# A change to a kernel

A Trainium2 kernel in raw Bass. Each change is traced through the code before it is run; then its result is given, and at the end why.

## The inputs

The reference program's inputs, by name, type and shape:

~~~text
L0_attn_inputs: float32 [8, 512, 256]
L0_attn_W_qkv: float32 [256, 4096]
L0_attn_W_out: float32 [2048, 256]
L0_ffn_alpha: float32 []
L0_ffn_w_gate: float32 [256, 8]
L0_ffn_b_gate: float32 [8]
L0_ffn_W1m: float32 [256, 1024]
L0_ffn_b1m: float32 [1024]
L0_ffn_W2m: float32 [1024, 256]
L0_ffn_b2m: float32 [256]
L0_ffn_W1e: float32 [8, 256, 1024]
L0_ffn_b1e: float32 [8, 1024]
L0_ffn_W2e: float32 [8, 1024, 256]
L0_ffn_b2e: float32 [8, 256]
L1_attn_W_write: float32 [256, 256]
L1_attn_W_read: float32 [256, 256]
L1_attn_decay: float32 [4]
L1_attn_log_alpha: float32 [4]
L1_ffn_g1: float32 [256]
L1_ffn_g2: float32 [256]
L1_ffn_wq: float32 [256, 256]
L1_ffn_wk: float32 [256, 64]
L1_ffn_wv: float32 [256, 64]
L1_ffn_wo: float32 [256, 256]
L1_ffn_gate: float32 [256, 4]
L1_ffn_w1: float32 [4, 256, 768]
L1_ffn_w2: float32 [4, 768, 256]
L1_ffn_w3: float32 [4, 256, 768]
~~~

## The kernel

This version passes the check below. Parts that the changes do not touch are left out, as marked.

~~~python
from contextlib import ExitStack
import concourse.bass as bass
import numpy as np
from concourse import mybir
F32 = mybir.dt.float32
F32R = mybir.dt.float32r
U32 = mybir.dt.uint32
ALU = mybir.AluOpType
ACT = mybir.ActivationFunctionType
AX = mybir.AxisListType
ds = bass.ds
P = 128
B, S, D = 8, 512, 256
KT = D // P
TT = S // P
# ... lines 16 to 18 left out
KVH = 16
HD = 64
def hold(ctx, nc, spent=None):
    def sb(name, shape, dt=F32):
        return ctx.enter_context(nc.sbuf_tensor(name, shape, dt))
    def ps(name, shape=(P, 512)):
# ... lines 25 to 31 left out
def wait_alone(engine, semaphore, value, ticks):
    engine.wait_ge(semaphore, value)
    engine.sem_inc(ticks, 1)
# ... lines 35 to 39 left out
NF = 1 + TOP
LEAD = 6
def layernorm_phase(nc, x_dram, ident, xh, xl, xsum, acc, w_gate, b_gate, alpha, row_sb, coef_sb, spent):
    XR = 3
    with ExitStack() as ctx:
# ... lines 45 to 57 left out
        at = sb("gt_at", [B, 8], U32)
# ... lines 59 to 69 left out
        scaled = sem("ln_scaled")
        shifted = sem("ln_shifted")
        cleared = sem("ln_cleared")
        turned = sem("ln_turned")
# ... lines 74 to 77 left out
        exped = sem("gt_exped")
# ... lines 79 to 82 left out
        def _(sp):
            for n in range(B):
                if n >= XR:
                    sp.wait_ge(turned, n - XR + 1)
# ... lines 87 to 95 left out
        def _(pool):
            pool.memset(ident[:], 0.0).then_inc(id_done, 1)
# ... lines 98 to 108 left out
        def _(dve):
            dve.memset(eps[:], EPS_LN).then_inc(eps_done, 1)
            def spread(n):
# ... lines 112 to 115 left out
                if n >= 2:
                    dve.wait_ge(normed, (n - 1) * 2)
                    dve.wait_ge(scaled, (n - 1) * 2)
                for i in range(TT):
                    dve.bn_aggr(mv[n % 2][:, i, :], stats[:, i, :]).then_inc(var_done, 1)
            def invert(n):
                dve.wait_ge(std_done, n + 1)
                dve.reciprocal(rstd[n % 2][:], std[:]).then_inc(rstd_done, 1)
                dve.wait_ge(rstd_done, n + 1)
                dve.scalar_tensor_tensor(out=shift[n % 2][:], in0=mv[n % 2][:, 0:2, 0], scalar=-1.0, in1=rstd[n % 2][:, 0:2],
                                         op0=ALU.mult, op1=ALU.mult).then_inc(shifted, 1)
# ... lines 127 to 153 left out
            dve.wait_ge(exped, 1)
# ... lines 155 to 165 left out
        def _(act):
# ... lines 167 to 172 left out
            def scale(n):
                act.wait_ge(shifted, n + 1)
                for i in range(2):
                    x = x_in[n % XR][:, i, :]
                    act.activation(x, x, ACT.Identity, bias=shift[n % 2][:, i:i + 1], scale=rstd[n % 2][:, i:i + 1])\
                        .then_inc(scaled, 1)
# ... lines 179 to 181 left out
            for n in range(B):
                if n + 1 < B:
                    scale(n + 1)
                act.wait_ge(turned, n + 1)
# ... lines 186 to 191 left out
            act.activation(logits[:], logits[:], ACT.Exp, bias=tiny[:, 0:1], accum_out=tiny[:, 1:2])\
                .then_inc(exped, 1)
        @block.tensor
        def _(pe):
            pe.wait_ge(id_done, 2)
            for n in range(B):
                pe.wait_ge(normed, n * 2 + 2)
                pe.wait_ge(scaled, n * 2 + 2)
# ... lines 200 to 204 left out
                ins.then_inc(turned, 1)
# ... lines 206 to 210 left out
def network_phase(nc, x_dram, w1_all, w2_all, b1_all, b2_all, ident, rows, coef, w1_early, w2_early, early_loaded,
                  xh_dram, xl_dram, acc, x1_dram, spent):
    R = B * NF
    with ExitStack() as ctx:
# ... lines 215 to 253 left out
        pool_ticks, sp_ticks = sem("nw_pool_ticks"), sem("nw_sp_ticks")
# ... lines 255 to 258 left out
        def _(sp):
# ... lines 260 to 280 left out
            load_half(sp.value_load(rows[0:1, 0:1], min_val=0, max_val=E0), 0, 1)
# ... lines 282 to 316 left out
        def pieces(par, m):
            c = slice(m * P, m * P + P)
# ... lines 319 to 321 left out
        def _(pool):
# ... lines 323 to 338 left out
            with pool.Fori(0, B // 2) as pair:
                for bp in range(2):
                    for f in range(NF):
                        r = pair * (2 * NF) + (bp * NF + f)
                        par = (bp * NF + f) % 2
                        for m in range(MT):
                            U = r * MT + m
                            if m == MT - LEAD:
                                wait_alone(pool, raw_loaded[1 - par],
                                           (pair * NF + (bp * NF + f + 1) // 2) * 48 + 48, pool_ticks)
                                wait_alone(pool, unit_done, r * MT + SLOTS, pool_ticks)
                            split_high(U + (LEAD + 1), par if m < MT - LEAD else 1 - par, (m + LEAD) % MT)
        @block.scalar
        def _(act):
# ... lines 353 to 361 left out
            with act.Fori(0, B // 2) as pair:
                for bp in range(2):
                    b = pair * 2 + bp
                    for f in range(NF):
                        par = (bp * NF + f) % 2
                        for m in range(MT):
# ... lines 368 to 378 left out
                            act.activation(hh[:, slot, :], hidden[:, slot, :], ACT.Copy,
                                           scale=coef_now[:, par:par + 1]).then_inc(h_high, 1)
# ... lines 381 to 384 left out
        def _(dve):
# ... lines 386 to 399 left out
            def mix(b, b_before):
                dve.wait_ge(gated, b + 1)
                for k in range(KT):
                    ins = dve.tensor_tensor(zT[:, k, :], zT[:, k, :], acc[:, k, ds(b_before * S, S)], ALU.mult)
# ... lines 404 to 451 left out
        def _(pe):
            pe.sem_inc(unit_done, SLOTS)
            def hidden_sums(U, pair, c):
# ... lines 455 to 459 left out
                w = slice(m * P, m * P + P)
# ... lines 461 to 465 left out
            def output_sums(U, c):
# ... lines 467 to 473 left out
                for k in range(KT):
                    w = slice(k * P, k * P + P)
# ... lines 476 to 480 left out
            def turn(b, half):
                if half == 0:
                    pe.wait_ge(mixed, b + 1)
                else:
                    pe.wait_ge(added, b * 2 + 1)
                for i in range(2):
                    for k in range(KT):
                        at = (2 * half + i) * P
                        ins = pe.transpose(z_ps[:, i * D + k * P:i * D + k * P + P], zT[:, k, at:at + P], ident[:])
                ins.then_inc(z_turned, 1)
            hidden_sums(0, 0, 0)
            hidden_sums(1, 0, 1)
            with pe.Fori(0, B // 2) as pair:
                for c in range(2 * NF * MT):
# ... lines 495 to 497 left out
                    if c % (NF * MT) in (4, 6):
                        turn(pair * 2 + c // (NF * MT), (c % (NF * MT) - 4) // 2)
            turn(B, 0)
            turn(B, 1)
def head_attention_phase(nc, w_heads, wo_heads, slopes, ident, xh, xl, acc, xh_dram, xl_dram, row_sb, coef_sb,
                         rows_dram, coef_dram, rows, coef, w1_all, w2_all, w1_early, w2_early, early_loaded, spent):
    with ExitStack() as ctx:
        sb, ps, sem = hold(ctx, nc, spent)
        rel = sb("at_rel", [P, S])
        slope_sb = sb("at_slope", [P, 2 * KVH])
# ... lines 508 to 512 left out
        qst = [sb(f"at_q{i}", [P, 2, S], F32R) for i in range(2)]
        k_twice = [sb(f"at_k_twice{i}", [P, 2, S], F32R) for i in range(2)]
        k_parts = sb("at_k_parts", [P, 2, S], F32R)
        vT = sb("at_vT", [P, S])
        v = [sb(f"at_v{i}", [P, TT, HD]) for i in range(2)]
        p_sb = sb("at_p", [P, 2 * TT, S])
        pT = [sb(f"at_pT{i}", [P, 2, TT, S]) for i in range(2)]
        nmax = sb("at_nmax", [P, 2 * TT])
        total = sb("at_total", [P, 2 * TT])
        recip = sb("at_recip", [P, 2 * TT])
        oh = [sb(f"at_oh{i}", [P, S], F32R) for i in range(2)]
        ol = [sb(f"at_ol{i}", [P, S], F32R) for i in range(2)]
        s_ps = [ps(f"at_s_ps{i}") for i in range(2)]
        t_ps = [ps(f"at_t_ps{i}") for i in range(2)]
        o_ps = ps("at_o_ps")
        m_ps = [ps(f"at_m_ps{i}") for i in range(3)]
# ... lines 529 to 533 left out
        k_copied = [sem("at_k_copied0"), sem("at_k_copied1")]
        consts = sem("at_consts")
        w_split = sem("at_w_split")
        wo_split = sem("at_wo_split")
        w_chain = sem("at_w_chain")
        scaled = sem("at_scaled")
        proj = sem("at_proj")
        scored = sem("at_scored")
        turned = sem("at_turned")
        summed = sem("at_summed")
        q_high = sem("at_q_high")
        vT_out = sem("at_vT_out")
        exped = sem("at_exped")
        o_high = sem("at_o_high")
        odd_out = sem("at_odd_out")
        even_out = sem("at_even_out")
        biased = sem("at_biased")
        masked = sem("at_masked")
        recips = sem("at_recips")
        proj_out = sem("at_proj_out")
        o_low = sem("at_o_low")
# ... lines 555 to 575 stand in the diff
            sp.dma_start(slope_sb[:], slopes).then_inc(slope_loaded, 16)
            for i in range(2):
                sp.dma_start(w_raw[i][:], w_heads[i]).then_inc(w_loaded[i], 16)
                sp.dma_start(wo_raw[i][:], wo_heads[i]).then_inc(w_loaded[i], 16)
            def copy_k(count, par):
                sp.wait_ge(proj_out, count)
                for half in range(2):
                    sp.dma_start(k_twice[par][HD * half:HD * half + HD, :, :].bitcast(F32), k_parts[0:HD, :, :].bitcast(F32))\
                        .then_inc(k_copied[par], 16)
            sp.dma_start(rows_dram, row_sb[:]).then_inc(gate_out, 16)
            sp.dma_start(coef_dram, coef_sb[:]).then_inc(gate_out, 16)
            copy_k(1, 0)
            copy_k(4, 1)
            sp.wait_ge(gate_out, 32)
            sp.dma_start(rows[:], rows_dram.rearrange("(a b) f -> a (b f)", a=1)).then_inc(gate_back, 16)
# ... lines 591 to 593 left out
            row = sp.value_load(rows[0:1, 0:1], min_val=0, max_val=E0)
# ... lines 595 to 597 left out
            with sp.Fori(0, KVH // 2) as jj:
                for jp in range(2):
                    j = jj * 2 + jp
                    with sp.Fori(0, PAIRS) as pair:
                        for par in range(2):
                            copy_k(kv_count(j * B + pair * 2 + (par + 2)), par)
                    to, half = ((xh_dram, xh), (xl_dram, xl))[jp]
                    sp.dma_start(to[:, :, ds(jj * S, S)], half[:, :, ds(jj * S, S)].bitcast(F32)).then_inc(spilled, 16)
                    sp.wait_ge(w_split, j + 1)
                    sp.wait_ge(wo_split, j + 1)
                    sp.dma_start(w_raw[jp][:], w_heads[ds((j + 2) % KVH, 1)].rearrange("a p k n -> p (a k) n"))\
                        .then_inc(w_loaded[jp], 16)
                    sp.dma_start(wo_raw[jp][:], wo_heads[ds((j + 2) % KVH, 1)].rearrange("a p n -> p (a n)"))\
                        .then_inc(w_loaded[jp], 16)
            sp.wait_ge(early_loaded, 32)
            sp.wait_ge(spilled, 32 * B)
            for i in range(2):
                sp.wait_ge(w_loaded[i], 32 * (KVH // 2 + 1))
                sp.wait_ge(k_copied[i], 32 * (KVH * B // 2 + 1))
        @block.gpsimd
        def _(pool):
            pool.iota(rel[:], [[-1, S]], base=S - P, channel_multiplier=1,
                      allow_small_or_imprecise_dtypes=True).then_inc(consts, 1)
            pool.wait_ge(consts, 1)
            pool.affine_select(out=rel[:], in_=rel[:], compare_op=ALU.is_ge, fill=BIG, base=S - P,
                               pattern=[[-1, S]], channel_multiplier=1).then_inc(consts, 1)
            def split(hi, lo, raw, n):
# ... lines 625 to 638 stand in the diff
            scale(0, 1)
            with pool.Fori(0, KVH // 2) as jj:
# ... lines 641 to 647 stand in the diff
                    with pool.Fori(1, PAIRS - 1) as pair:
                        for par in range(2):
                            body(j * B + pair * 2 + par)
                    pool.wait_ge(proj, j * (5 * B) + q_count(B - 1))
                    wait_alone(pool, w_loaded[1 - jp], (jj + jp) * 32 + 32, pool_ticks)
                    split(wh[:], wl[:], w_raw[1 - jp][:], j * 2 + 2).then_inc(w_split, 1)
                    body(j * B + (B - 2))
                    body(j * B + (B - 1))
        @block.scalar
        def _(act):
            def take_q(count, par):
                act.wait_ge(proj, count)
                act.activation(qst[par][:, 0, :], m_ps[1 - par][:], ACT.Copy, scale=-HD ** -0.5).then_inc(q_high, 1)
            def take_kv(count, par, half=None):
                act.wait_ge(proj, count)
                if half is not None:
                    act.wait_ge(k_copied[1 - par], half * 32 + 32)
# ... lines 665 to 677 stand in the diff
                act.activation(oh[par][:], o_ps[:], ACT.Copy).then_inc(o_high, 1)
            act.sem_inc(odd_out, 1)
# ... lines 680 to 703 stand in the diff
            dve.sem_inc(masked, 2)
            for tile in (woh, wol):
                dve.tensor_copy(tile[:], acc[:, 0, 0:D])
            dve.memset(v[1][:], 0.0)
            dve.memset(pT[1][:], 0.0).then_inc(zeroed, 1)
            dve.wait_ge(slope_loaded, 16)
            dve.wait_ge(consts, 2)
            def set_bias(j, first, count):
                for h in range(2):
                    at = h if first else ds((j * 2 + h) % (2 * KVH), 1)
                    slope = slope_sb[:, h:h + 1] if first else slope_sb[:, at]
                    dve.tensor_scalar(bias[:, h, :], rel[:], slope, None, ALU.mult).then_inc(biased, 1)
                dve.wait_ge(biased, count)
            def q_rest(n, par):
                dve.wait_ge(q_high, n + 1)
                dve.scalar_tensor_tensor(out=qst[par][:, 1, :], in0=m_ps[1 - par][:], scalar=-HD ** -0.5,
                                         in1=qst[par][:, 0, :].bitcast(F32), op0=ALU.mult, op1=ALU.subtract)\
                    .then_inc(proj_out, 1)
            def k_rest(n, par):
                dve.wait_ge(vT_out, n + 1)
                dve.tensor_tensor(k_parts[0:HD, 1, :], m_ps[par][0:HD, :], k_parts[0:HD, 0, :].bitcast(F32),
                                  ALU.subtract).then_inc(proj_out, 1)
            def values(count, par):
                dve.wait_ge(proj, count)
# ... lines 728 to 744 stand in the diff
                at = acc[:, m, ds(b * S, S)]
                dve.tensor_tensor(at, m_ps[2 if m else par][:], at, ALU.add).then_inc(proj_out, 1)
            def rest_o(n, par):
# ... lines 748 to 779 stand in the diff
            with dve.Fori(0, KVH) as j:
                with dve.Fori(0, PAIRS - 1) as pair:
                    for par in range(2):
# ... lines 783 to 854 stand in the diff
                    if k == TT - 1 and last is not None:
                        last()
                    for h in range(2):
                        ins = pe.matmul(o_ps[HD * h:HD * h + HD, k * P:S], v[par][:, k, :],
# ... lines 859 to 901 stand in the diff
                with pe.Fori(1, PAIRS - 1) as pair:
                    for par in range(2):
# ... lines 904 to 912 stand in the diff
EPS_RMS = 1.1920928955078125e-07
def recurrence_phase(nc, x1_dram, w_write, w_read, decay, log_alpha, ident, y, r1, s_dram):
    with ExitStack() as ctx:
        sb, ps, sem = hold(ctx, nc)
        x_in = [sb(f"rc_x{i}", [P, TT, D]) for i in range(2)]
        stats = sb("rc_stats", [P, TT, 6])
        mv = sb("rc_mv", [P, TT, 2])
        std = sb("rc_std", [P, 2, TT])
        rstd = sb("rc_rstd", [P, TT])
        squares = sb("rc_squares", [P, TT, D])
        sq_sum = sb("rc_sq_sum", [P, TT])
# ... lines 924 to 928 left out
        ahead = sb("rc_ahead", [P, S])
# ... lines 930 to 953 left out
        turned = sem("rc_turned")
        turn_out = sem("rc_turn_out")
# ... lines 956 to 994 left out
        def _(pool):
            pool.iota(ahead[:], [[1, S]], base=-1, channel_multiplier=-1,
# ... lines 997 to 1002 left out
        def _(act):
# ... lines 1004 to 1006 left out
            def rms(n):
# ... lines 1008 to 1014 left out
                act.activation(std[:, 1, :], sq_sum[:], ACT.Sqrt, scale=1.0 / D, bias=eps[:, 1:2]).then_inc(rms_done, 1)
            def take_turn(n, k):
                act.wait_ge(turned, KT * n + k + 1)
                act.activation(yT[n % 2][:, k, 1:S + 1], n_ps[k][:], ACT.Copy).then_inc(turn_out, 1)
# ... lines 1019 to 1026 left out
            act.activation(gam[:], gam[:], ACT.Exp, scale=-1.0).then_inc(act_chain, 1)
# ... lines 1028 to 1030 left out
            for h in range(RH):
                act.activation(factor[:, h, :], ahead[:], ACT.Exp, scale=gam[:, h:h + 1], bias=la[:, h:h + 1])\
# ... lines 1033 to 1054 left out
        def _(dve):
# ... lines 1056 to 1063 left out
            def norm(n):
                dve.wait_ge(std_done, n + 1)
                dve.reciprocal(rstd[:], std[:, 0, :]).then_inc(rstd_done, 1)
# ... lines 1067 to 1070 left out
            def invert_rms(n):
                dve.wait_ge(rms_done, n + 1)
                dve.reciprocal(r1[:, n * TT:n * TT + TT], std[:, 1, :]).then_inc(r1_done, 1)
# ... lines 1074 to 1091 left out
            dve.tensor_scalar(ahead[:], ahead[:], 0.0, None, ALU.max).then_inc(dve_chain, 1)
# ... lines 1093 to 1126 left out
        def _(pe):
            def turn(n, k):
                pe.wait_ge(normed, n * TT + TT)
                if n == 1:
                    pe.wait_ge(value_out, k + 1)
                if n >= 2:
                    pe.wait_ge(s_done, 2 * (n - 2) + k + 1)
                for i in range(TT):
                    ins = pe.transpose(n_ps[k][:, P * i:P * i + P], y[:, n * TT + i, P * k:P * k + P], ident[:])
                ins.then_inc(turned, 1)
            def values(n, half):
                pe.wait_ge(turn_out, KT * n + KT)
                for i in range(2):
                    for k in range(KT):
                        at = 1 + (2 * half + i) * P
                        ins = pe.matmul(n_ps[half][:, i * D:i * D + D], yT[n % 2][:, k, at:at + P], ww[:, k, :],
                                        start=(k == 0), stop=(k == KT - 1))
                ins.then_inc(valued, 1)
            def dots(n, g, t):
# ... lines 1146 to 1148 left out
                for h in range(2):
                    rows = slice(HD * h, HD * h + HD)
                    pe.matmul(d_ps[t % 2][h][:, 0:WIDTHS[t]], yT[n % 2][rows, g, P * t:P * t + P],
                              yT[n % 2][rows, g, 1 + P * t:1 + S], start=True, stop=True).then_inc(dotted, 1)
            def reads(n, g, i):
# ... lines 1154 to 1158 left out
                for h in range(2):
                    head = 2 * g + h
                    ins = pe.matmul(r_ps[g][HD * h:HD * h + HD, P * i:S], v[n % 2][:, i, HD * head:HD * head + HD],
# ... lines 1162 to 1177 left out
            for k in range(KT):
                turn(0, k)
            pe.wait_ge(w_loaded, 64)
            for half in range(2):
                values(0, half)
# ... lines 1183 to 1213 left out
QD = D // QH
KV1 = 4
REP = QH // KV1
# ... lines 1217 to 1219 left out
WIDTH = 2 * S + S // 2
# ... lines 1221 to 1226 left out
    m, block, half, h, r = np.ix_(range(2), range(2), range(2), range(4), range(QD // 2))
# ... lines 1228 to 1239 left out
def spread_tables():
    table = np.zeros((P, 2, 4, P), np.float32)
    for n in range(4):
        for r in range(P):
            e, c, d = r // 64, r % 64 // QD, r % QD
            if c < 3:
                first = 64 * ((n // 2 + c // 2) % 2)
# ... lines 1247 to 1249 left out
def attention_phase(nc, w_proj, w_out, g1, ropes, spreads, ident, y, r1, recip_dram):
    with ExitStack() as ctx:
# ... lines 1252 to 1269 left out
        pT = [sb(f"aa_pT{i}", [P, REP, WIDTH]) for i in range(2)]
# ... lines 1271 to 1277 left out
        recip = sb("aa_recip", [P, QD])
        late = sb("aa_late", [P, P], F32R)
# ... lines 1280 to 1283 left out
        m_ps = [ps(f"aa_m_ps{i}") for i in range(2)]
# ... lines 1285 to 1298 left out
        scored = sem("aa_scored")
        masked = sem("aa_masked")
# ... lines 1301 to 1303 left out
        exped = sem("aa_exped")
# ... lines 1305 to 1313 left out
        GROUPS = B * KV1
# ... lines 1315 to 1345 left out
        def _(sp):
# ... lines 1347 to 1349 left out
            sp.dma_start(pT[1][:].rearrange("p h c -> p (h c)")[:, 0:2 * S], spreads.rearrange("p a b c -> p (a b c)")).then_inc(tables_loaded, 16)
# ... lines 1351 to 1378 left out
            def spread_out(G):
                pair, low = G // 2, 64 * (G % 2)
                sp.wait_ge(inverted, G + 1)
                sp.dma_start(recip_dram[G % 2].rearrange("h (j c) -> (h j) c", c=QD), recip[:]).then_inc(recip_out, 16)
# ... lines 1383 to 1411 left out
        def _(pool):
# ... lines 1413 to 1416 left out
            pool.memset(pT[0][:, :, 0:S], 0.0).then_inc(cleared, 1)
# ... lines 1418 to 1422 left out
            for i in range(2):
                for e in range(2):
                    pool.wait_ge(cleared, 2 * i + e + 1)
                    other = slice(64 - 64 * e, P - 64 * e)
                    pool.tensor_copy(k_all[i][other, e, :, :], pT[0][other, :, 0:S]).then_inc(cleared, 1)
# ... lines 1428 to 1461 left out
        def _(act):
            def exps(n, s, piece):
                done = (n * STEPS1 + s) * PIECES + piece
                N = S if piece < 2 else S // 2
                if s % REP == 0 and piece == 0 and group_of(n, s) >= 2:
                    act.wait_ge(weighed, group_of(n, s) - 1)
                act.wait_ge(pieced, done + 1)
                act.activation(pT[group_of(n, s) % 2][:, s % REP, piece * S:piece * S + N], b_ps[done % 3][:, 0:N], ACT.Exp, scale=-1.0)\
                    .then_inc(exped, 1)
# ... lines 1471 to 1476 left out
            def take_q(n, i):
                act.wait_ge(made, made_by(n, f"p{i}"))
                act.activation(q_all[n % 2][:, i, :], bank_of(n, f"p{i}")[:], ACT.Copy).then_inc(act_out, 1)
            def take_x(n, k):
                act.wait_ge(made, made_by(n, f"x{k}"))
                act.activation(xrT[:, k, :], bank_of(n, f"x{k}")[:], ACT.Copy, scale=g1_sb[:, k:k + 1]).then_inc(act_out, 1)
# ... lines 1483 to 1490 left out
            def take_o(G):
                act.wait_ge(weighed, G + 1)
                if G > 0:
                    act.wait_ge(packed, 16 * REP * G)
                    act.wait_ge(totals_in, 16 * G)
                act.activation(o_sb[:], o_ps[:], ACT.Copy).then_inc(o_out, 1)
# ... lines 1497 to 1510 left out
            late = None
            for n in range(B):
                for s in range(STEPS1):
# ... lines 1514 to 1519 left out
                    late = side_job(n, s, 1)
# ... lines 1521 to 1524 left out
        def _(dve):
# ... lines 1526 to 1531 left out
            def take_k(n):
                dve.wait_ge(made, made_by(n, "kk"))
                bank = bank_of(n, "kk")
                dve.tensor_tensor(turn1[low, 2, :], bank[low, :], rope[low, 2, :], ALU.mult)
                dve.tensor_tensor(turn2[low, 2, :], bank[high, :], rope[high, 2, :], ALU.mult).then_inc(dve_out, 1)
# ... lines 1537 to 1547 left out
            def mask(G, h, i):
                done = (G * REP + h) * TT + i
                N = (i + 1) * P
                dve.wait_ge(scored, done + 1)
                dve.tensor_tensor_reduce(out=a_ps[i % 2][:, 0:N], in0=a_ps[i % 2][:, 0:N], in1=hidden[:, S - N:S], scale=1.0,
                                         scalar=BIG, op0=ALU.add, op1=ALU.min, accum_out=nmax[:, G % 2, i, h:h + 1])\
                    .then_inc(masked, 1)
            def part(G):
                dve.wait_ge(masked, (G + 1) * REP * TT)
# ... lines 1557 to 1563 left out
            def invert(G):
                dve.wait_ge(totals_in, 16 * (G + 1))
                if G > 0:
                    dve.wait_ge(recip_out, 16 * G)
                dve.reciprocal(recip[:], totals[:]).then_inc(inverted, 1)
# ... lines 1569 to 1589 left out
            dve.tensor_copy(spread[:].rearrange("p a b c -> p (a b c)"), pT[1][:].rearrange("p h c -> p (h c)")[:, 0:2 * S]).then_inc(set_up, 1)
            for i in range(2):
                dve.tensor_copy(twice[:, i, :], ident[:]).then_inc(set_up, 1)
# ... lines 1593 to 1595 left out
            dve.tensor_copy(late[:], hidden[:, S - P:S]).then_inc(set_up, 1)
# ... lines 1597 to 1634 left out
        def _(pe):
            def bank_free(n, name):
                i = PLACE[n, name] - 2
                if i >= 0:
                    pe.wait_ge(act_out if BY_ACT[i] else dve_out, out_by(i))
# ... lines 1640 to 1645 left out
            def project(n, name):
                if name == "kk":
                    pe.wait_ge(act_out, out_by(PLACE[n, "x1"]))
                bank_free(n, name)
                for k in range(KT):
                    ins = pe.matmul(bank_of(n, name)[:], wp[:, k, PROJ[name]:PROJ[name] + P], xrT[:, k, :],
                                    start=(k == 0), stop=(k == KT - 1))
                ins.then_inc(made, 1)
# ... lines 1654 to 1678 left out
            def project_out(n, half):
                pe.wait_ge(normed, 2 * n + 2)
                bank_free(n, f"out{half}")
                for i in range(2):
                    at = (2 * half + i) * P
                    for pair in range(2):
                        ins = pe.matmul(bank_of(n, f"out{half}")[:, i * D:i * D + D], oT[:, pair, at:at + P], wo[:, pair, :],
                                        start=(pair == 0), stop=(pair == 1))
                ins.then_inc(made, 1)
            def score(G, h, i):
                n, g = divmod(G, KV1)
                head = g * REP + h
                N = (i + 1) * P
                done = (G * REP + h) * TT + i
                if h == 0 and i == 0:
                    pe.wait_ge(act_out, out_by(max(PLACE[n, f"k{g}"], PLACE[n, f"p{2 * g}"])))
                if h == 2 and i == 0:
                    pe.wait_ge(act_out, out_by(PLACE[n, f"p{2 * g + 1}"]))
                if done >= 2:
                    pe.wait_ge(masked, done - 1)
                pe.matmul(a_ps[i % 2][:, 0:N], q_all[n % 2][:, head // 2, N - P:N], k_all[n % 2][:, head % 2, g, 0:N],
                          start=True, stop=True).then_inc(scored, 1)
            def piece(n, s, part):
# ... lines 1702 to 1713 left out
                N = len(blocks) * P
                pe.matmul(b_ps[done % 3][:, 0:N], late[:], twice[:].rearrange("p a q -> p (a q)")[:, 0:N],
                          start=False, stop=True).then_inc(pieced, 1)
            def weigh(G, k):
                n, g = divmod(G, KV1)
                if k == 0:
                    pe.wait_ge(exped, REP * PIECES * (G + 1))
                    if G > 0:
                        pe.wait_ge(o_out, G)
                for h in range(REP):
                    ins = pe.matmul(o_ps[VP * h:VP * h + VP, k * P:S], v[n % 2][:, k, g, :],
                                    pT[G % 2][:, h, BLOCK_AT[k]:BLOCK_AT[k] + S - k * P], start=(k == 0), stop=(k == TT - 1))
                if k == TT - 1:
                    ins.then_inc(weighed, 1)
# ... lines 1728 to 1766 left out
            for n in range(B):
                for s in range(STEPS1):
                    G, h = group_of(n, s), s % REP
                    ahead = G + 2 < GROUPS
# ... lines 1771 to 1800 left out
TILES = (CH * T + E1 * (S - 1)) // S
# ... lines 1802 to 1824 left out
        at = t * TT + i
        pool.indirect_dma_start(xg[:, i, :], None, rows_dram, bass.IndirectOffsetOnAxis(places[:, at:at + 1], 0))\
            .then_inc(got, 16)
def routing_phase(nc, g2, gate, tables, ident, y, w1, w3, w2, w13_raw, w2_raw, w_loaded, owner, places, shares, xg, got,
# ... lines 1829 to 1831 left out
    with ExitStack() as ctx:
# ... lines 1833 to 1851 left out
        late = sb("rt_late", [1, TILES, E1 - 1])
        first = sb("rt_first", [1, TILES])
# ... lines 1854 to 1873 left out
        turned = sem("rt_turned")
# ... lines 1875 to 1878 left out
        exped = sem("rt_exped")
# ... lines 1880 to 1888 left out
        dve_ticks = sem("rt_dve_ticks")
# ... lines 1890 to 2056 left out
        def _(pe):
            def turn(b, par):
                pe.wait_ge(normed, b * TT + TT)
                for k in range(KT):
                    for i in range(TT):
                        ins = pe.transpose(y_ps[par][k][:, P * i:P * i + P], yr[:, b * TT + i, P * k:P * k + P], ident[:])
                ins.then_inc(turned, 1)
# ... lines 2064 to 2092 left out
def expert_phase(nc, w1, w3, w2, g2, w13_raw, w2_raw, w_loaded, ident, y, owner, places, shares, xg, got, rows_dram,
                 acc_dram, x1_dram, s_dram, out_dram):
    with ExitStack() as ctx:
# ... lines 2096 to 2114 left out
        turned = sem("ex_turned")
# ... lines 2116 to 2187 left out
        def _(act):
# ... lines 2189 to 2200 left out
            def take_out(t):
# ... lines 2202 to 2204 left out
                for i in range(2):
                    act.activation(o_sb[t % 2][:, i, :], o_ps[0][:, i * D:i * D + D], ACT.Copy,
                                   scale=shares[:, t * TT + i:t * TT + i + 1]).then_inc(taken_a, 1)
# ... lines 2208 to 2284 left out
        def _(pe):
# ... lines 2286 to 2305 left out
            def output_sums(t, m):
# ... lines 2307 to 2311 left out
                for i in range(TT):
                    bank = o_ps[i // 2][:, i % 2 * D:i % 2 * D + D]
# ... lines 2314 to 2328 left out
def recurrent_kernel(nc, x, w_heads, wo_heads, slopes, w_gate, b_gate, alpha, w1_all, w2_all, b1_all, b2_all, w_write,
# ... lines 2330 to 2339 left out
    with ExitStack() as whole:
        sb, _, _ = hold(whole, nc)
        ident = sb("ident", [P, P])
        spent = []
        with ExitStack() as layer0:
            sb, _, _ = hold(layer0, nc)
            xsum = sb("xsum", [P, KT, B])
            rows = sb("rows", [1, B * NF], U32)
# ... lines 2348 to 2436 left out
~~~

## The check

Each version is built for the chip and then run in the instruction-level simulator with its race detector on. The run must end, and the outputs must be finite and agree with the reference within bounds. A version can fail by a data race, a semaphore race, a deadlock, NaN or inf, wrong values, a read of memory that it has not written, or a refusal by the build. The simulator fills memory that was never written with NaN and refuses most reads of bytes that still belong to an earlier tile.

## Change 1, to the kernel above

~~~diff
--- before.py
+++ after.py
@@ -555,21 +555,26 @@
         zeroed = sem("at_zeroed")
         pool_ticks, dve_ticks, pe_ticks = sem("at_pool_ticks"), sem("at_dve_ticks"), sem("at_pe_ticks")
         block = ctx.enter_context(nc.Block())
-        AHEAD0 = 6
+        def block_of(j):
+            return (j + TT - 1) % TT
         def turned_half(half):
             return t_ps[half][:].rearrange("p (h k q) -> p h k q", h=2, q=HD)
-        def ahead(t, qt):
-            return (t, 2 * qt + AHEAD0) if qt < TT - AHEAD0 // 2 else (t + 1, 2 * qt + AHEAD0 - 2 * TT)
-        def soon(t, qt):
-            return (t, qt + 2) if qt + 2 < TT else (t + 1, qt + 2 - TT)
+        def turned_at(j):
+            qt = block_of(j)
+            return slice(qt % 2 if qt < 2 else 0, (qt % 2 if qt < 2 else 0) + qt + 1)
+        def score_at(j):
+            first = P if block_of(j) == 1 else 0
+            return slice(first, first + (block_of(j) + 1) * P)
+        def soon(t, j):
+            return (t, j + 2) if j + 2 < TT else (t + 1, j + 2 - TT)
         def kv_count(n):
             return n * 5 + (-3)
         def q_count(n):
-            return n * 5
+            return n * 5 + (-2)
         def v_count(n):
             return n * 5 + 1
         def out_count(n, m):
-            return n * 5 + (13 + m)
+            return n * 5 + (15 - m)
         PAIRS = B // 2
         @block.sync
         def _(sp):
@@ -625,14 +630,14 @@
                 pool.tensor_scalar(hi, raw, 1.0, 1.0, ALU.mult, ALU.mult).then_inc(w_chain, 1)
                 pool.wait_ge(w_chain, n + 1)
                 return pool.tensor_tensor(lo, raw, hi.bitcast(F32), ALU.subtract)
-            def scale(t, qt):
-                wait_alone(pool, recips, t * TT + (qt + 1), pool_ticks)
-                for u in (2 * qt, 2 * qt + 1):
-                    p = p_sb[:, u, 0:(qt + 1) * P]
+            def scale(t, j):
+                wait_alone(pool, recips, t * TT + (j + 1), pool_ticks)
+                for u in (2 * j, 2 * j + 1):
+                    p = p_sb[:, u, 0:(block_of(j) + 1) * P]
                     pool.tensor_scalar(p, p, recip[:, u:u + 1], 1.0, ALU.mult, ALU.mult).then_inc(scaled, 1)
             def body(t):
-                for qt in range(TT):
-                    scale(*soon(t, qt))
+                for j in range(TT):
+                    scale(*soon(t, j))
             pool.wait_ge(w_loaded[0], 32)
             split(wh[:], wl[:], w_raw[0][:], 0).then_inc(w_split, 1)
             scale(0, 0)
@@ -641,7 +646,7 @@
                 for jp in range(2):
                     j = jj * 2 + jp
                     body(j * B)
-                    pool.wait_ge(proj, j * (5 * B) + out_count(-1, 1))
+                    pool.wait_ge(proj, j * (5 * B) + out_count(-1, 0))
                     wait_alone(pool, w_loaded[jp], jj * 32 + 32, pool_ticks)
                     split(woh[:], wol[:], wo_raw[jp][:], j * 2 + 1).then_inc(wo_split, 1)
                     body(j * B + 1)
@@ -665,13 +670,14 @@
                 act.activation(k_parts[0:HD, 0, :], m_ps[par][0:HD, :], ACT.Copy)
                 act.activation(vT[HD:P, :], m_ps[par][HD:P, :], ACT.Copy).then_inc(vT_out, 1)
             def exps(n, u):
-                N = (u // 2 + 1) * P
+                N = (block_of(u // 2) + 1) * P
                 act.wait_ge(masked, n * 8 + (u + 3))
                 act.activation(p_sb[:, u, 0:N], p_sb[:, u, 0:N], ACT.Exp, bias=nmax[:, u:u + 1],
                                scale=-1.0, accum_out=total[:, u:u + 1]).then_inc(exped, 1)
-            def turn_out(n, qt, par):
-                act.wait_ge(turned, n * TT + (qt + 1))
-                act.activation(pT[par][:, :, 0:qt + 1, qt * P + HD:qt * P + P], turned_half(1)[:, :, 0:qt + 1, :],
+            def turn_out(n, j, par):
+                qt = block_of(j)
+                act.wait_ge(turned, n * TT + (j + 1))
+                act.activation(pT[par][:, :, 0:qt + 1, qt * P + HD:qt * P + P], turned_half(1)[:, :, turned_at(j), :],
                                ACT.Copy).then_inc(odd_out, 1)
             def take_o(n, par):
                 act.wait_ge(summed, n + 1)
@@ -680,24 +686,28 @@
             take_kv(1, 0)
             take_q(2, 0)
             take_kv(4, 1, 0)
-            for u in range(AHEAD0):
+            take_q(5, 1)
+            for u in range(2 * TT):
                 exps(0, u)
             with act.Fori(0, KVH * B // 2) as pair:
                 for par in range(2):
                     t = pair * 2 + par
-                    for qt in range(TT):
-                        n, u = ahead(t, qt)
-                        if qt == 0:
-                            take_q(q_count(t + 1), 1 - par)
-                        exps(n, u)
-                        turn_out(t, qt, par)
-                        exps(n, u + 1)
-                        if qt == 0:
-                            take_o(t, 1 - par)
-                        if qt == 1:
-                            take_kv(kv_count(t + 2), par, pair + par)
+                    turn_out(t, 0, par)
+                    exps(t + 1, 0)
+                    exps(t + 1, 1)
+                    turn_out(t, 1, par)
+                    turn_out(t, 2, par)
+                    take_o(t, 1 - par)
+                    exps(t + 1, 2)
+                    exps(t + 1, 3)
+                    exps(t + 1, 4)
+                    take_kv(kv_count(t + 2), par, pair + par)
+                    exps(t + 1, 5)
+                    take_q(q_count(t + 2), par)
+                    turn_out(t, 3, par)
+                    exps(t + 1, 6)
+                    exps(t + 1, 7)
             take_o(KVH * B, 1)
-            take_q(q_count(KVH * B + 1), 1)
         @block.vector
         def _(dve):
             dve.sem_inc(even_out, 1)
@@ -728,17 +738,18 @@
                 dve.tensor_copy(v[par][:].rearrange("p i d -> p (i d)"), m_ps[par][:, 0:TT * HD])\
                     .then_inc(proj_out, 1)
             def mask(n, u):
-                N = (u // 2 + 1) * P
+                N = (block_of(u // 2) + 1) * P
                 wait_alone(dve, scored, n * 8 + (u + 1), dve_ticks)
-                dve.tensor_tensor_reduce(out=p_sb[:, u, 0:N], in0=s_ps[u % 2][:, 0:N],
+                dve.tensor_tensor_reduce(out=p_sb[:, u, 0:N], in0=s_ps[u % 2][:, score_at(u // 2)],
                                          in1=bias[:, u % 2, S - N:S], scale=1.0, scalar=BIG, op0=ALU.add,
                                          op1=ALU.min, accum_out=nmax[:, u:u + 1]).then_inc(masked, 1)
-            def invert(n, qt):
-                dve.wait_ge(exped, n * 8 + (2 * qt + 2))
-                dve.reciprocal(recip[:, 2 * qt:2 * qt + 2], total[:, 2 * qt:2 * qt + 2]).then_inc(recips, 1)
-            def turn_out(n, qt, par):
-                dve.wait_ge(turned, n * TT + (qt + 1))
-                dve.tensor_copy(pT[par][:, :, 0:qt + 1, qt * P:qt * P + HD], turned_half(0)[:, :, 0:qt + 1, :])\
+            def invert(n, j):
+                dve.wait_ge(exped, n * 8 + (2 * j + 2))
+                dve.reciprocal(recip[:, 2 * j:2 * j + 2], total[:, 2 * j:2 * j + 2]).then_inc(recips, 1)
+            def turn_out(n, j, par):
+                qt = block_of(j)
+                dve.wait_ge(turned, n * TT + (j + 1))
+                dve.tensor_copy(pT[par][:, :, 0:qt + 1, qt * P:qt * P + HD], turned_half(0)[:, :, turned_at(j), :])\
                     .then_inc(even_out, 1)
             def add_out(n, par, b, m, skipped=0):
                 dve.wait_ge(proj, out_count(n, m) + (-skipped))
@@ -748,32 +759,36 @@
                 dve.wait_ge(o_high, n + 1)
                 dve.tensor_tensor(ol[par][:], o_ps[:], oh[par][:].bitcast(F32), ALU.subtract).then_inc(o_low, 1)
             def body(t, par, b_before, new_head=None):
-                for qt in range(TT):
-                    n, u = ahead(t, qt)
-                    if u == 0 and new_head is not None:
-                        dve.wait_ge(masked, t * 8 + 10)
-                        set_bias(new_head, False, new_head * 2 + 2)
-                    if qt == 3:
-                        add_out(t + (-1), 1 - par, b_before, 0)
-                    mask(n, u)
-                    invert(*soon(t, qt))
-                    mask(n, u + 1)
-                    if qt == 0:
-                        q_rest(t + 1, 1 - par)
-                    turn_out(t, qt, par)
-                    if qt == 1:
-                        values(v_count(t + 1), 1 - par)
-                        rest_o(t, 1 - par)
-                    if qt == 2:
-                        k_rest(t + 2, par)
-                    if qt == 3:
-                        add_out(t + (-1), 1 - par, b_before, 1)
+                if new_head is not None:
+                    dve.wait_ge(masked, t * 8 + 10)
+                    set_bias(new_head, False, new_head * 2 + 2)
+                turn_out(t, 0, par)
+                mask(t + 1, 0)
+                mask(t + 1, 1)
+                invert(*soon(t, 0))
+                values(v_count(t + 1), 1 - par)
+                turn_out(t, 1, par)
+                turn_out(t, 2, par)
+                for u in range(2, 6):
+                    mask(t + 1, u)
+                invert(*soon(t, 1))
+                invert(*soon(t, 2))
+                k_rest(t + 2, par)
+                rest_o(t, 1 - par)
+                q_rest(t + 2, par)
+                turn_out(t, 3, par)
+                mask(t + 1, 6)
+                mask(t + 1, 7)
+                invert(*soon(t, 3))
+                add_out(t + (-1), 1 - par, b_before, 1)
+                add_out(t + (-1), 1 - par, b_before, 0)
             set_bias(0, True, 2)
             k_rest(0, 0)
             q_rest(0, 0)
             values(3, 0)
             k_rest(1, 1)
-            for u in range(AHEAD0):
+            q_rest(1, 1)
+            for u in range(2 * TT):
                 mask(0, u)
             invert(0, 0)
             invert(0, 1)
@@ -783,72 +798,67 @@
                         body(j * B + pair * 2 + par, par, (pair * 2 + (par + B - 1)) % B)
                 body(j * B + (B - 2), 0, B - 3)
                 body(j * B + (B - 1), 1, B - 2, new_head=j + 1)
-            q_rest(KVH * B + 1, 1)
             rest_o(KVH * B, 1)
-            for m in range(KT):
-                add_out(KVH * B - 1, 1, B - 1, m, skipped=2)
+            for m in (1, 0):
+                add_out(KVH * B - 1, 1, B - 1, m, skipped=3)
         @block.tensor
         def _(pe):
-            def project(bank, w, b):
+            def project(bank, w, b, last=None):
                 terms = [(wh, xh), (wl, xh), (wh, xl)]
                 for i, (weight, x) in enumerate(terms):
                     for k in range(KT):
+                        if i == 2 and k == 0 and last is not None:
+                            last()
                         ins = pe.matmul(bank[:], weight[:, k, w:w + P], x[:, k, ds(b * S, S)],
                                         start=(i == 0 and k == 0), stop=(i == 2 and k == KT - 1))
                 ins.then_inc(proj, 1)
-            def project_q(n, par, b):
-                pe.wait_ge(proj_out, q_count(n) + (-2))
-                project(m_ps[1 - par], 0, b)
-            def project_kv(n, par, b):
-                pe.wait_ge(proj_out, kv_count(n) + (-2))
-                project(m_ps[par], P, b)
+            def project_q(n, par, b, last):
+                project(m_ps[1 - par], 0, b, last)
+            def project_kv(n, par, b, last):
+                project(m_ps[par], P, b, last)
             def turn_v(n, par):
                 for i in range(TT):
                     ins = pe.transpose(m_ps[par][:, HD * i:HD * i + HD], vT[HD:P, P * i:P * i + P], ident[HD:P, HD:P])
                 ins.then_inc(proj, 1)
-            def project_out(n, par, skipped=0):
-                pe.wait_ge(o_low, n + 2)
-                for m in range(KT):
+            def project_out(n, par, bank_free, last):
+                for m in (1, 0):
                     bank = m_ps[2 if m else par]
-                    pe.wait_ge(proj_out, out_count(n, m) + (-5 if m else -2 - skipped))
+                    if m == 0:
+                        bank_free()
                     for i, (w, o) in enumerate([(woh, oh), (wol, oh), (woh, ol)]):
+                        if m == 0 and i == 2:
+                            last()
                         ins = pe.matmul(bank[:], w[:, m * P:m * P + P], o[par][:], start=(i == 0), stop=(i == 2))
                     ins.then_inc(proj, 1)
-            def values_free(n, out):
+            def values_free(n):
                 pe.wait_ge(vT_out, n + 1)
-                wait_alone(pe, proj_out, out, pe_ticks)
-            def turned_out(n):
-                pe.wait_ge(even_out, n * TT + (TT + 1))
-                pe.wait_ge(odd_out, n * TT + (TT + 1))
-            def operands(n, half):
-                pe.wait_ge(proj_out, q_count(n))
-                pe.wait_ge(k_copied[half[1]], half[0])
-            def turnable(n, qt):
-                pe.wait_ge(even_out, n * TT + (qt + 1))
-                pe.wait_ge(odd_out, n * TT + (qt + 1))
-                pe.wait_ge(scaled, n * 8 + (2 * qt + 2))
-            def score(n, par, u, between=None, late=None):
-                N = (u // 2 + 1) * P
-                at = slice(u // 2 * P, u // 2 * P + P)
-                pe.wait_ge(masked, n * 8 + (u + 2))
+            def turnable(n, before, upto):
+                pe.wait_ge(even_out, n * TT + (before + 1))
+                pe.wait_ge(odd_out, n * TT + (before + 1))
+                pe.wait_ge(scaled, n * 8 + 2 * upto)
+            def score(n, par, j, late=None):
+                u, qt = 2 * j, block_of(j)
+                at = slice(qt * P, qt * P + P)
+                N = (qt + 1) * P
+                if j != 2:
+                    pe.wait_ge(masked, n * 8 + (u + 2))
                 for i, (q, k) in enumerate([(0, 0), (1, 0), (0, 1)]):
-                    if i == 1 and between is not None:
-                        between()
                     if i == 2 and late is not None:
-                        turnable(*late)
+                        late()
                     for h in range(2):
                         rows = slice(HD * h, HD * h + HD)
-                        ins = pe.matmul(s_ps[h][:, 0:N], qst[par][rows, q, at], k_twice[par][rows, k, 0:N],
+                        ins = pe.matmul(s_ps[h][:, score_at(j)], qst[par][rows, q, at], k_twice[par][rows, k, 0:N],
                                         start=(i == 0), stop=(i == 2))
                         if i == 2:
                             ins.then_inc(scored, 1)
-            def turn(qt):
+            def turn(j):
+                qt = block_of(j)
                 for h in range(2):
                     for k in range(qt + 1):
                         for half in range(2):
                             rows = slice(HD * half, HD * half + HD)
-                            ins = pe.transpose(turned_half(half)[:, h, k, :], p_sb[rows, 2 * qt + h, k * P:k * P + P],
-                                               ident[rows, rows])
+                            ins = pe.transpose(turned_half(half)[:, h, turned_at(j).start + k, :],
+                                               p_sb[rows, 2 * j + h, k * P:k * P + P], ident[rows, rows])
                 ins.then_inc(turned, 1)
             def weigh(n, par, last=None):
                 for k in range(TT):
@@ -859,43 +869,48 @@
                                         pT[par][:, h, k, k * P:S], start=(k == 0), stop=(k == TT - 1))
                 ins.then_inc(summed, 1)
             def body(t, half, par, b_next, new_head=None, new_out=None):
-                for qt in range(TT):
-                    n, u = ahead(t, qt)
-                    n_par = 1 - par if u < 2 * qt else par
-                    if qt == 0:
-                        def between():
-                            values_free(t + 1, v_count(t + 1) + (-2))
-                            turned_out(t + (-1))
-                        score(n, n_par, u, between, (t, qt))
-                    else:
-                        score(n, n_par, u, None, (t, qt))
-                    turn(qt)
-                    if qt == 0:
-                        turn_v(t + 1, 1 - par)
-                        weigh(t + (-1), 1 - par, lambda: operands(t + 1, ((half + par) * 32 + 32, 1 - par)))
-                    if qt == 1:
-                        if new_head is not None:
-                            pe.wait_ge(w_split, new_head + 1)
-                        project_kv(t + 2, par, b_next)
-                    if qt == 2:
-                        if new_out is not None:
-                            pe.wait_ge(wo_split, new_out + 1)
-                        project_out(t + (-1), 1 - par)
-                    if qt == 3:
-                        project_q(t + 2, par, b_next)
+                def next_turnable():
+                    turnable(t, 3, 4)
+                    pe.wait_ge(o_low, t + 1)
+                def next_unit():
+                    turnable(t + 1, 0, 1)
+                    pe.wait_ge(k_copied[par], half * 32 + 64)
+                turn(0)
+                score(t + 1, 1 - par, 0, lambda: values_free(t + 1))
+                turn_v(t + 1, 1 - par)
+                weigh(t + (-1), 1 - par, lambda: turnable(t, 1, 3))
+                turn(1)
+                turn(2)
+                score(t + 1, 1 - par, 1)
+                score(t + 1, 1 - par, 2)
+                if new_head is not None:
+                    pe.wait_ge(w_split, new_head + 1)
+                project_kv(t + 2, par, b_next, lambda: pe.wait_ge(proj_out, v_count(t + 1)))
+                project_q(t + 2, par, b_next, next_turnable)
+                turn(3)
+                score(t + 1, 1 - par, 3)
+                if new_out is not None:
+                    pe.wait_ge(wo_split, new_out + 1)
+                project_out(t + (-1), 1 - par, lambda: pe.wait_ge(proj_out, q_count(t + 2)), next_unit)
             pe.wait_ge(zeroed, 1)
             pe.wait_ge(w_split, 1)
             project(m_ps[0], P, 0)
             project(m_ps[1], 0, 0)
-            values_free(0, 1)
+            values_free(0)
+            pe.wait_ge(proj_out, 1)
             turn_v(0, 0)
             pe.wait_ge(proj_out, 2)
             project(m_ps[1], P, 1)
             pe.wait_ge(proj_out, 3)
             project(m_ps[0], 0, 1)
             pe.wait_ge(k_copied[0], 32)
-            for u in range(0, AHEAD0, 2):
-                score(0, 0, u)
+            for j in range(TT):
+                score(0, 0, j)
+            pe.wait_ge(proj_out, 5)
+            pe.wait_ge(k_copied[1], 32)
+            pe.wait_ge(even_out, 1)
+            pe.wait_ge(odd_out, 1)
+            pe.wait_ge(scaled, 2)
             with pe.Fori(0, KVH) as j:
                 body(j * B, j * PAIRS, 0, 2)
                 body(j * B + 1, j * PAIRS, 1, 3, new_out=j)
@@ -904,9 +919,9 @@
                         body(j * B + pair * 2 + par, j * PAIRS + pair, par, pair * 2 + (par + 2))
                 body(j * B + (B - 2), j * PAIRS + (PAIRS - 1), 0, 0, new_head=j + 1)
                 body(j * B + (B - 1), j * PAIRS + (PAIRS - 1), 1, 1)
-            turned_out(KVH * B - 1)
             weigh(KVH * B - 1, 1)
-            project_out(KVH * B - 1, 1, skipped=2)
+            pe.wait_ge(o_low, KVH * B + 1)
+            project_out(KVH * B - 1, 1, lambda: (pe.wait_ge(proj_out, 5 * KVH * B + 5), pe.wait_ge(vT_out, KVH * B + 2)), lambda: None)
 RH = D // HD
 WIDTHS = [S - P * i for i in range(TT)]
 STARTS = [sum(WIDTHS[:i]) for i in range(TT)]
~~~

### Trace

1. The hunks in order, all in `head_attention_phase`.
 - Helpers: `AHEAD0` and `ahead` go. `block_of(j)` gives 3,0,1,2. `turned_at` and `score_at` place blocks 0 and 1 side by side in `t_ps` and `s_ps`. The counts on `proj`/`proj_out` change.
 - Pool: `scale` is indexed by `j`, and the `out_count(-1, 1)` wait becomes `out_count(-1, 0)`.
 - ACT: `exps`, `turn_out`, and an unrolled body with `take_q`, `take_kv` and `take_o` moved.
 - DVE: `mask`, `invert`, `turn_out`, and a body in which `values`, `rest_o`, `k_rest`, `q_rest` and `add_out` move.
 - PE: `project*`, `values_free`, `turnable`, `score`, `turn`, a reordered body, new prologue waits and a new tail.

2. Do the counts match the new issue order? PE's prologue gives kv0=1, q0=2, turn_v0=3, kv1=4, q1=5. Body t then adds turn_v(t+1)=5t+6, kv(t+2)=5t+7, q(t+2)=5t+8, out m=1 5t+9, out m=0 5t+10.
 The helpers give `v_count(t+1)` = 5t+6, `kv_count(t+2)` = 5t+7, `q_count(t+2)` = 5t+8 and `out_count(t-1, m)` = 5t+10-m. DVE increments `proj_out` in the same order: `values`, `k_rest`, `q_rest`, `add_out` 1, `add_out` 0. All agree at t=0 (6 to 10) and at t=7 (41 to 45).

3. Can the waits form a cycle? In body t PE's `turn(3)` needs `scaled` 8t+8, hence `invert(t, 3)`, which is `soon(t, 1)`. DVE reaches it after the masks of units t+1 u=2..5, which need `score` j=1 and j=2. PE issues those before `project_q`, where `next_turnable` waits.
 `o_low` t+1 needs `rest_o`, behind `k_rest(t + 2, par)`, which needs `vT_out` t+3, which needs kv(t+2). PE has issued that already.
 `next_unit` needs `scaled` 8(t+1)+2, hence `invert(t+1, 0)` from `soon(t, 2)`, also earlier on DVE. No cycle appears in the printed lines.

4. Are `p_sb` columns reused too soon? `mask(t + 1, 0)` follows `turn_out(t, 0, par)` on DVE, whose wait is `turned` 4t+1, so PE has read slots 0 and 1. Slots 2 to 5 follow `turn_out` 1 and 2, and slots 6 and 7 follow `turn_out` 3. Closed by those `turned` waits.

5. Are `qst` and `k_twice` safe? `take_q(q_count(t + 2), par)` waits for `proj` 5t+8, after all scores of unit t, which ran in body t-1 on PE. The copy into `k_twice[par]` follows kv(t+2), likewise. `next_unit` asks `k_copied[par]` for `half * 32 + 64`: at t=0 this is 64, the prologue copy plus unit 2's. These hold.

6. Is `m_ps[par]` free when `project_kv(t + 2, par, ...)` starts, since its entry wait was removed? Its last reader is `add_out(..., 0)` at the end of DVE's body t-1. PE has already passed `score(t + 1, 1 - par, 1)`, which waits for `masked` 8(t+1)+4, met only after `mask(t+1, 1)`. That mask follows the `add_out` on DVE, which is strict FIFO by the Trainium skill's "PSUM — Partial Sum Buffer". For q(t+2) on `m_ps[1 - par]`, the `last` of kv(t+2), issued before it, waits for `v_count(t + 1)`, so `values` has read it.

7. Is `v` protected when `values` moves? The new DVE body has:
 `invert(*soon(t, 0))`
 `values(v_count(t + 1), 1 - par)`
 `turn_out(t, 1, par)`.
 `values` holds `dve.wait_ge(proj, count)` and then `dve.tensor_copy(v[par]...`, so it writes `v[1 - par]` once `proj` reaches 5t+6. PE's order is:
 `turn_v(t + 1, 1 - par)`
 `weigh(t + (-1), 1 - par, lambda: turnable(t, 1, 3))`
 `turn(1)`.
 `turn_v`'s last transpose raises `proj` to 5t+6. Only then does `weigh` read `v[par][:, k, :]` with par argument `1 - par`, the same buffer, for all four k.

8. Does another DVE wait put `values` behind `weigh`? The preceding ones in body t, those for `new_head` apart, are:
 - `turn_out(t, 0)`: `turned` 4t+1, before `weigh`;
 - `mask(t+1, 0)` and `mask(t+1, 1)`: `scored` from `score` j=0, before `turn_v`;
 - `invert(t, 2)`: `exped` 8t+6, raised by ACT in body t-1 (the prologue for t=0).
 None waits on `summed` or on `turned` 4t+2. In the removed DVE body, `values` stood after `turn_out(t, 1, par)`, whose `turned` 4t+2 comes from `turn(1)`, after `weigh`. That ordering went away with the move.

9. First trip, t=0, par=0: `turn_v(1, 1)` raises `proj` to 6; PE starts `weigh(-1, 1)` reading the zeros in `v[1]`; DVE writes `v[1]` for unit 1 on `proj` 6. In a middle trip, t=3, `weigh(2, 0)` reads `v[0]` while unit 4's `values` writes it after `proj` 21. In the last body, t=127, `values` for unit 128 writes `v[0]` against `weigh(126, 0)`.
 `weigh` pauses at k=3 in `last()` for `turnable(t, 1, 3)`, which needs `scaled` 8t+6 and both turned-out counts. That makes overlap easier: DVE may replace block 3 of `v` before PE reads it. Nothing orders the write after the read.

10. Does the shared `t_ps` bank have an order? PE runs `turn(1)` and `turn(2)` with no wait between. The readers' `turn_out(t, 1, par)` waits only for `turned` 4t+2, raised at the end of `turn(1)`. ACT can therefore read slot 0 of `t_ps[1]`, and DVE that of `t_ps[0]`, while `turn(2)` writes slots 1 and 2 of those banks. The columns are disjoint, but "PSUM — Partial Sum Buffer" says two engines in one bank and quadrant at once collide whatever the columns.

11. Does `s_ps` have the same exposure? `if j != 2:` drops the `masked` wait. After `score` j=1, DVE may read columns 0:128 of `s_ps[0]` while PE writes 128:384 of that bank. This is a second bank conflict. `start` in j=2 clears bits, not data, so j=1's sums survive.

12. Tail: `weigh(KVH * B - 1, 1)` follows the last `next_unit`, which covers all four turns of unit 127. The closing out counts, 5·128+14 less 3 for m=1 and 15 less 3 for m=0, are 651 and 652; after the loop `proj` is 645. The additional projections bring it only to 647. Using n=127 instead, `out_count` gives 649 and 650, less 3: 646 and 647. The first arithmetic used n=128; with the code's `KVH * B - 1` the counts match.

13. The certain fault is the unordered pair on `v[1 - par]`: `values` for unit t+1 against `weigh` for unit t-1, open from the first body on identical bytes. The bank conflicts on `t_ps` and `s_ps` are the same kind of failure. No deadlock or count error was found to precede them. The race detector is expected to report a data race in the first body.

Verdict before the run: it fails with a data race (chance of passing: 4 in 100).

### Result

The version failed with a data race.

~~~text
PsumBankConflict: PSUM bank conflict (core 0): DVE READ(at_s_ps0) and the earlier PE WRITE(at_s_ps0) both use PSUM bank 0, partitions 0-31, and nothing orders them: the earlier instruction is PE instruction #111 and engine DVE is only synchronized with PE instructions through #105.
Prior Instruction I-1881 :  PE Matmult out=[dt.float32@at_s_ps0_set+128:[[512, 128], [1, 256]]] in=[dt.float32r@at_k_twice0_set+512:[[1024, 64], [1, 256]], dt.float32r@at_q0_set+128:[[1024, 64], [1, 128]]] start_tensor_calc=False stop_tensor_calc=True tile_size=(64, 128) tile_position=(0, 0)  update:S[at_scored]++1
Current Instruction I-1326 : DVE TENSOR_TENSOR_REDUCE_ADD_MIN out=[dt.float32@at_p_set+1024:[[4096, 128], [1, 128]], dt.float32@at_nmax_set+2:[[8, 128], [1, 1]]] in=[dt.float32@at_s_ps0_set:[[512, 128], [1, 128]], dt.float32@at_bias_set+384:[[1024, 128], [1, 128]], 1000000000000000000000000000000, 1] isa_opcode=174 verify=True op_name=TENSOR_TENSOR_REDUCE_ADD_MIN rd1_en=True subdim=0 shape=CustomDveShape.TTSS imm2=0.0 row=1 perf_max=0 stateful=False 
~~~

## Trying a fix

Step 11: DVE's mask(0, 2) reads `at_s_ps0` columns 0:128; PE #111 writes 128:384 for j=2, while DVE knows PE through #105. The mask must wait for j=2's `scored`. Step 10's `t_ps` readers need both turns; steps 7 to 9's `values` belongs behind `turned`.

~~~diff
--- before.py
+++ after.py
@@ -677,5 +677,5 @@
             def turn_out(n, j, par):
                 qt = block_of(j)
-                act.wait_ge(turned, n * TT + (j + 1))
+                act.wait_ge(turned, n * TT + (3 if j == 1 else j + 1))
                 act.activation(pT[par][:, :, 0:qt + 1, qt * P + HD:qt * P + P], turned_half(1)[:, :, turned_at(j), :],
                                ACT.Copy).then_inc(odd_out, 1)
@@ -740,5 +740,5 @@
             def mask(n, u):
                 N = (block_of(u // 2) + 1) * P
-                wait_alone(dve, scored, n * 8 + (u + 1), dve_ticks)
+                wait_alone(dve, scored, n * 8 + (u + (3 if u // 2 == 1 else 1)), dve_ticks)
                 dve.tensor_tensor_reduce(out=p_sb[:, u, 0:N], in0=s_ps[u % 2][:, score_at(u // 2)],
                                          in1=bias[:, u % 2, S - N:S], scale=1.0, scalar=BIG, op0=ALU.add,
@@ -749,5 +749,5 @@
             def turn_out(n, j, par):
                 qt = block_of(j)
-                dve.wait_ge(turned, n * TT + (j + 1))
+                dve.wait_ge(turned, n * TT + (3 if j == 1 else j + 1))
                 dve.tensor_copy(pT[par][:, :, 0:qt + 1, qt * P:qt * P + HD], turned_half(0)[:, :, turned_at(j), :])\
                     .then_inc(even_out, 1)
@@ -767,6 +767,6 @@
                 mask(t + 1, 1)
                 invert(*soon(t, 0))
+                turn_out(t, 1, par)
                 values(v_count(t + 1), 1 - par)
-                turn_out(t, 1, par)
                 turn_out(t, 2, par)
                 for u in range(2, 6):
~~~

Masks u=2 and u=3 now wait for `scored` 8n+5 and 8n+6, the ends of j=2 in their own banks. Both `turn_out` readers of j=1 wait for 4t+3, after `turn(2)` and therefore after `weigh`, so `values` is ordered too. PE has no wait between the paired writes, so no cycle appears, and `proj_out` keeps its order. The remaining risk is an ordering that rests on left-out lines. Chance of passing: 88 in 100.

The patched version passed the check.

The run confirms that the four hunks together pass; none was tested alone, and the patched version was not run on a chip. In the cause, "mask(0, 2)" states a unit that the message does not print: unit 0 is likely, read from the early PE numbers and buffer 0. The patch cures the fault. It gives up the overlap of block 0's readers with block 1's writes, and of `values` with `weigh`; the packing stays.

## Why change 1 failed

The rule that decides the case is that of the Trainium skill's PSUM page: two engines in one bank and quadrant must be ordered, even on disjoint columns. In the kernel before, every `score` waited for `masked` n*8+(u+2), so both masks of the previous block came first.

A chip can be harmed where the two accesses overlap in time: the skill page measures status 1004 and wrong data for colliding reads.

The trace in hindsight. The verdict of a data race was right, but step 13 ranked another fault first, although step 11 holds the reported pair.

Step 13 is very likely false in expecting the report "in the first body": the early PE numbers and buffer 0 point to the prologue's `score(0, 0, j)` loop, before any body.

The `v` race of steps 7 to 9 follows from the code but was not run to a message. The patched version lacks it: `values` stands after `turn_out(t, 1, par)`, hence after `weigh`. The `t_ps` conflict of step 10 is absent too, since both `turn_out` functions wait for `turned` 4t+3 at j=1. The result settles neither directly.

To carry over. When a change packs two blocks into the same bank and quadrants of PSUM and drops the wait between their writes, check that each read of the first block by another engine is still ordered, directly or through other waits, either before the first write of the second or after its last. Check the prologue as well as the body.
